# Two-layer graph block with layer norm in raw Bass: adjacency read once, bit-packed in SBUF, second propagation overlapped with the first

A Trainium2 kernel in raw Bass, reviewed for correctness before it was run.

## The reference

~~~python
import numpy as np
import jax
import jax.numpy as jnp
def _softmax(x, axis=-1):
    return jax.nn.softmax(x, axis=axis)
def _gelu(x):
    return jax.nn.gelu(x, approximate=True)
def _silu(x):
    return jax.nn.silu(x)
def _sigmoid(x):
    return jax.nn.sigmoid(x)
def _layernorm(x, axis=-1, eps=1e-05):
    m = jnp.mean(x, axis=axis, keepdims=True)
    v = jnp.var(x, axis=axis, keepdims=True)
    return (x - m) / jnp.sqrt(v + eps)
def _scatter_add(tgt, idx, src, axis=0):
    return tgt.at[idx].add(src)
def _segment_sum(src, seg, n):
    return jax.ops.segment_sum(src, seg, n)
kernel_name = 'mk_adj_preln_d1_adj_r2_b011e8'
def setup_inputs(seed: int=0):
    np.random.seed(seed)
    _w = jnp.asarray
    def _rec_inputs():
        import jax
        import jax.numpy as jnp
        _gk = jax.random.key(seed)
        x = -0.0005207 + 1.001 * jax.random.normal(jax.random.fold_in(_gk, 1), (8192, 128), jnp.float32)
        _a = jax.random.bernoulli(jax.random.fold_in(_gk, 2), 0.00195312, (8192, 8192))
        _af = _a.astype(jnp.float32)
        adj = _af
        return (x, adj)
    x, adj = _rec_inputs()
    def _L0_gnn_setup():
        import jax, jax.numpy as jnp
        import numpy as np
        N = 8192
        U = 128
        AVG_DEGREE = 32
        key = jax.random.key(seed)
        kx, ka, kw = jax.random.split(key, 3)
        x = jax.random.normal(kx, (N, U), dtype=jnp.float32)
        adj = (jax.random.uniform(ka, (N, N)) < AVG_DEGREE / N).astype(jnp.float32)
        W = jax.random.normal(kw, (U, U), dtype=jnp.float32) * 0.05
        b = jnp.zeros((U,), dtype=jnp.float32)
        return {'x': x, 'adj': adj, 'W': W, 'b': b}
    _L0_gnn_all = _L0_gnn_setup()
    _L0_gnn_in = {k: v for k, v in _L0_gnn_all.items() if k in ('W', 'b')}
    del _L0_gnn_all
    return {'x': x, 'adj': adj, 'L0_gnn_W': _L0_gnn_in['W'], 'L0_gnn_b': _L0_gnn_in['b']}
def reference(x, adj, L0_gnn_W, L0_gnn_b):
    import jax
    import jax.numpy as jnp
    def _L0_gnn_ref(x, adj, W, b):
        import jax, jax.numpy as jnp
        import numpy as np
        N = 8192
        U = 128
        AVG_DEGREE = 32
        adj = jax.lax.stop_gradient(adj)
        neigh1 = adj @ x
        x1 = jax.nn.swish(neigh1 @ W + b)
        neigh2 = adj @ x1
        x2 = jax.nn.swish(neigh2 @ W + b)
        return x2
    h = jnp.maximum(_layernorm(x, axis=-1), 0.0)
    x = x + _L0_gnn_ref(h, adj, L0_gnn_W, L0_gnn_b)
    return x
_drawn_inputs = setup_inputs
def setup_inputs(seed=0):
    import zlib
    import numpy as np
    out = dict(_drawn_inputs(seed))
    spreads = {'L0_gnn_b': (0.0, 0.1)}
    factors = {}
    for name, (base, spread) in spreads.items():
        noise = np.random.default_rng([zlib.crc32(name.encode()), seed]).standard_normal(out[name].shape)
        drawn = base * np.exp(spread * noise) if base else spread * noise
        out[name] = jnp.asarray(drawn.astype(out[name].dtype))
    for name, factor in factors.items():
        out[name] = (out[name] * factor).astype(out[name].dtype)
    return out
~~~

## The kernel

A first version; none has passed the check yet.

The kernel computes the pre-norm, both adjacency products with their swish layers, and the residual, while reading the 256 MiB adjacency from HBM only once. Each chunk becomes fp8 for the first product and is folded to one bit per entry in SBUF. The second product unpacks those bits in units as soon as the x1 rows they need exist, so most of it runs beside the later row blocks. Activations are split into high and low fp16 parts for accuracy, and a tail finishes the units that depend on the last stage and adds x.

~~~python
from contextlib import ExitStack
import concourse.bass as bass
from concourse import mybir
P = 128
N = 8192
U = 128
KT = N // P
NB = 512
RB = N // NB
TPB = NB // P
TPC = 4
CHUNK = TPC * NB
CH = KT // TPC
GT = 8
GR = KT // GT
SLOTS = 4
F8_SLOTS = 4
NS = 4
RPS = RB // NS
WORDS = NB // 4
ONE8 = 2.0
PART_SCALE = 256.0
UNSCALE = 1.0 / (ONE8 * PART_SCALE)
LIMIT = 32768.0
EPS = 1e-5
LN_PIECES = 4
LN_T = KT // LN_PIECES
HALVES_AFTER = {0: [], 1: [2, 5], 2: [0, 1, 3, 4, 5, 6], 3: [0, 1, 2, 3, 3, 4, 5, 6, 6, 7]}
def sums_of(stage):
    if stage == 0:
        return []
    return [[(k, stage - 1) for k in range(stage)]] + [[(stage - 1, n)] for n in range(stage - 1)]
def units_of(stage):
    return [unit for one in sums_of(stage) for unit in one]
UNIT_BASE = [RPS * sum(len(units_of(s)) for s in range(stage)) for stage in range(NS + 1)]
COPY_BASE = [RPS * max(stage - 1, 0) for stage in range(NS + 1)]
ADD_BASE = [RPS * sum(max(s - 1, 0) for s in range(stage)) for stage in range(NS + 1)]
def packed_slot(k, n):
    if n < NS - 1:
        return n * NS + k
    return [packed_slot(0, 0), packed_slot(1, 0), packed_slot(0, 1), packed_slot(1, 1)][k]
def graph_block(nc, x, adj, w, b, out):
    f32, f16, f8 = mybir.dt.float32, mybir.dt.float16, mybir.dt.float8e4
    u32 = mybir.dt.uint32
    ALU = mybir.AluOpType
    ACT = mybir.ActivationFunctionType
    AX = mybir.AxisListType
    x_v = x.rearrange("(p t) u -> p t u", t=KT)
    out_v = out.rearrange("(p t) u -> p t u", t=KT)
    ctx = ExitStack()
    with ctx:
        def sb(name, shape, dt):
            return ctx.enter_context(nc.sbuf_tensor(name, shape, dt))
        def pb(name):
            return ctx.enter_context(nc.psum_tensor(name, [P, NB], f32))
        def sem(name):
            return ctx.enter_context(nc.semaphore(name))
        ring = sb("adj_ring", [P, SLOTS, CHUNK], f32)
        x_all = ring[:, :, :].rearrange("p s (t u) -> p (s t) u", u=U)
        f8ring = sb("f8_ring", [P, F8_SLOTS, GT * NB], f8)
        packed = sb("packed", [P, 12, 2, RPS, WORDS], u32)
        x_stage = packed[:, 4:12].rearrange("p a b c w -> p (a b c w)").bitcast(f32)\
            .rearrange("p (t u) -> p t u", u=U)
        h_hi = sb("h_hi", [P, KT, U], f16)
        h_lo = sb("h_lo", [P, KT, U], f16)
        x1_hi = sb("x1_hi", [P, KT, U], f16)
        x1_lo = sb("x1_lo", [P, KT, U], f16)
        acc = sb("acc", [P, RB - RPS, NB], f32)
        unpacked = sb("unpacked", [P, 2, GT, 2, WORDS], u32)
        folded = sb("folded", [P, 4 * WORDS], u32)
        w_sb = sb("w_sb", [P, U], f32)
        b_sb = sb("b_sb", [P, U], f32)
        neigh = sb("neigh", [P, NB], f32)
        act = neigh
        stats = sb("stats", [P, LN_T, 6], f32)
        ln_a = sb("ln_a", [P, LN_T], f32)
        ln_b = sb("ln_b", [P, LN_T], f32)
        ln_c = sb("ln_c", [P, LN_T], f32)
        ln_r = sb("ln_r", [P, LN_T], f32)
        ln_n = sb("ln_n", [P, LN_T], f32)
        strays = sb("strays", [P, RB * CH], f32)
        tops = sb("tops", [P, RB], f32)
        found = sb("found", [P, 4], f32)
        ones = sb("ones", [P, 1], f32)
        flag = sb("flag", [1, 1], u32)
        neigh_t = [f8ring[:, i].bitcast(f32)[:, 0:NB] for i in range(2)]
        act_t = [f8ring[:, 2 + i].bitcast(f32)[:, 0:NB] for i in range(2)]
        bank_first = pb("bank_first")
        bank_z = pb("bank_z")
        bank_sum = [pb(f"bank_sum{i}") for i in range(3)]
        bank_flag = pb("bank_flag")
        x_loaded = [sem(f"x_loaded{i}") for i in range(LN_PIECES)]
        w_loaded = sem("w_loaded")
        chunk_loaded = [sem(f"chunk_loaded{i}") for i in range(SLOTS)]
        f8_made = sem("f8_made")
        chunk_checked = sem("chunk_checked")
        pack_steps = sem("pack_steps")
        ln_steps = sem("ln_steps")
        ln_vars = sem("ln_vars")
        ln_roots = sem("ln_roots")
        ln_scales = sem("ln_scales")
        h_full = sem("h_full")
        h_high = sem("h_high")
        h_ready = sem("h_ready")
        groups_done = sem("groups_done")
        neigh_copied = sem("neigh_copied")
        z_summed = sem("z_summed")
        z_biased = sem("z_biased")
        act_done = sem("act_done")
        x1_high = sem("x1_high")
        x1_ready = sem("x1_ready")
        unit_unpacked = sem("unit_unpacked")
        unit_used = sem("unit_used")
        acc_copied = sem("acc_copied")
        acc_added = sem("acc_added")
        residual_added = sem("residual_added")
        x_reloaded = sem("x_reloaded")
        out_stored = sem("out_stored")
        flag_steps = sem("flag_steps")
        flag_summed = sem("flag_summed")
        flag_ready = sem("flag_ready")
        def f8_tile(group_slot, t):
            return f8ring[:, group_slot, t * NB:(t + 1) * NB]
        def unit_tile(slot, half, t):
            return unpacked[:, slot, t, half, :].bitcast(f8)
        def tiles(buf, rb):
            return buf[:, bass.ds(rb * TPB, TPB), :]
        def as_tiles(buf):
            return buf.rearrange("p (t u) -> p t u", u=U)
        def settled(eng, count):
            return count if isinstance(count, int) else eng.snap(count)
        def unit_slot(unit_in_stage, stage):
            return unit_in_stage % 2 if stage < NS else (unit_in_stage + 1) % 2
        def halves_at(stage, group):
            found_halves = []
            where = [(s, i, len(one)) for s, one in enumerate(sums_of(stage)) for i in range(len(one))]
            for q, g in enumerate(HALVES_AFTER[stage]):
                if g == group:
                    s, i, n = where[q // 2]
                    found_halves.append((q // 2, q % 2, i == 0 and q % 2 == 0, i == n - 1 and q % 2 == 1, s))
            return found_halves
        def stages(eng, body):
            body(0, 0)
            with eng.Fori(1, RPS) as r:
                body(0, r)
            for stage in range(1, NS):
                with eng.Fori(0, RPS) as r:
                    body(stage, r)
        block = ctx.enter_context(nc.Block())
        @block.sync
        def _(sp):
            for i in range(LN_PIECES):
                sp.dma_start(x_stage[:, i * LN_T:(i + 1) * LN_T, :],
                             x_v[:, i * LN_T:(i + 1) * LN_T, :]).then_inc(x_loaded[i], 16)
                if i == 0:
                    sp.dma_start(ring[:, 0, :], adj[0, 0]).then_inc(chunk_loaded[0], 16)
                    sp.dma_start(w_sb[:, :], w).then_inc(w_loaded, 16)
                    sp.dma_start(b_sb[:, :], b.partition_broadcast(P)).then_inc(w_loaded, 16)
                    sp.dma_start(ring[:, 1, :], adj[0, 1]).then_inc(chunk_loaded[1], 16)
            def loads(stage, r):
                first = stage == 0 and isinstance(r, int)
                rb = r + RPS * stage
                for c in range(CH):
                    if first and c < 2:
                        continue
                    if not (first and c < SLOTS):
                        sp.wait_ge(chunk_checked, rb * CH + (c - SLOTS + 1))
                    sp.dma_start(ring[:, c % SLOTS, :], adj[rb, c]).then_inc(chunk_loaded[c % SLOTS], 16)
            stages(sp, loads)
            sp.wait_ge(chunk_checked, RB * CH)
            sp.dma_start(x_all, x_v).then_inc(x_reloaded, 16)
            def stores(n, t):
                sp.wait_ge(residual_added, t + 1)
                sp.dma_start(tiles(out_v, n), tiles(x_all, n)).then_inc(out_stored, 16)
            with sp.Fori(0, RPS) as i:
                stores(i + (RB - RPS), i)
            with sp.Fori(0, RB - RPS) as i:
                stores(i, i + RPS)
            sp.wait_ge(out_stored, 16 * RB)
        @block.scalar
        def _(sc):
            def ln_piece(i):
                part = x_stage[:, i * LN_T:(i + 1) * LN_T, :]
                sc.wait_ge(ln_vars, i + 1)
                nc.scalar.activation(ln_c[:, :], ln_b[:, :], ACT.Sqrt).then_inc(ln_roots, 1)
                sc.wait_ge(ln_scales, i + 1)
                for t in range(LN_T):
                    last = nc.scalar.activation(part[:, t, :], part[:, t, :], ACT.Relu,
                                                bias=ln_n[:, t:t + 1], scale=ln_r[:, t:t + 1])
                last.then_inc(h_full, 1)
                sc.wait_ge(h_full, i + 1)
                nc.scalar.activation(h_hi[:, i * LN_T:(i + 1) * LN_T, :], part, ACT.Copy)\
                  .then_inc(h_high, 1)
            def copy_neigh(done):
                sc.wait_ge(groups_done, done * GR)
                sc.wait_ge(x1_ready, done - 1)
                nc.scalar.activation(neigh[:, :], bank_first[:, :], ACT.Copy, scale=UNSCALE)\
                  .then_inc(neigh_copied, 1)
            def swish(done):
                sc.wait_ge(z_biased, done)
                nc.scalar.activation(act[:, :], act[:, :], ACT.Silu).then_inc(act_done, 1)
            def row_block(stage, r):
                first = stage == 0 and isinstance(r, int)
                rb = r + RPS * stage
                for g in range(GR):
                    if first and g % 2 == 0:
                        ln_piece(g // 2)
                    if not (first and g < F8_SLOTS):
                        sc.wait_ge(groups_done, rb * GR + (g - F8_SLOTS + 1))
                        sc.wait_ge(pack_steps, rb * (3 * GR) + (3 * (g - F8_SLOTS) + 1))
                    for half in range(2):
                        c = 2 * g + half
                        loaded = settled(sc, rb * (16 * CH // SLOTS) + 16 * (c // SLOTS + 1))
                        sc.wait_ge(chunk_loaded[c % SLOTS], 16)
                        sc.wait_ge(chunk_loaded[c % SLOTS], loaded)
                        nc.scalar.activation(f8ring[:, g % F8_SLOTS, half * CHUNK:(half + 1) * CHUNK],
                                             ring[:, c % SLOTS, :], ACT.Copy, scale=ONE8,
                                             saturate=False).then_inc(f8_made, 1)
                    if g == 0 and not first:
                        copy_neigh(rb)
                    if g == 2 and not first:
                        swish(rb)
                if stage:
                    sc.wait_ge(unit_used, r * len(units_of(stage)) + (UNIT_BASE[stage] + stage))
                    nc.scalar.activation(acc[:, bass.ds(r + RPS * (stage - 1), 1), :], bank_sum[0][:, :],
                                         ACT.Copy, scale=UNSCALE).then_inc(acc_copied, 1)
            stages(sc, row_block)
            copy_neigh(RB)
            swish(RB)
            def tail_swish(e, t):
                sc.wait_ge(z_biased, t + (RB + 1))
                nc.scalar.activation(act_t[e % 2], act_t[e % 2], ACT.Silu).then_inc(act_done, 1)
            with sc.Fori(0, RPS // 2) as i:
                for e in range(2):
                    t = i * 2 + e
                    sc.wait_ge(unit_used, t * NS + (UNIT_BASE[NS] + NS))
                    sc.wait_ge(z_summed, t + (RB - 1))
                    nc.scalar.activation(neigh_t[e], bank_sum[e][:, :], ACT.Copy, scale=UNSCALE)\
                      .then_inc(acc_copied, 1)
                    if e == 1:
                        tail_swish(0, i * 2)
                tail_swish(1, i * 2 + 1)
            with sc.Fori(0, (RB - RPS) // 4) as i:
                for e in range(4):
                    tail_swish(e, i * 4 + (e + RPS))
        @block.vector
        def _(ve):
            def ln_piece(i):
                part = x_stage[:, i * LN_T:(i + 1) * LN_T, :]
                steps = [i * 7]
                def link(instruction):
                    instruction.then_inc(ln_steps, 1)
                    steps[0] += 1
                    ve.wait_ge(ln_steps, steps[0])
                ve.wait_ge(x_loaded[i], 16)
                if i:
                    ve.wait_ge(h_full, i)
                for t in range(LN_T):
                    last = nc.vector.bn_stats(stats[:, t, :], part[:, t, :])
                link(last)
                nc.vector.tensor_tensor(ln_a[:, :], stats[:, :, 1], stats[:, :, 4], ALU.subtract)
                nc.vector.tensor_tensor(ln_n[:, :], stats[:, :, 1], stats[:, :, 4], ALU.add)
                link(nc.vector.tensor_tensor(ln_b[:, :], stats[:, :, 2], stats[:, :, 5], ALU.add))
                link(nc.vector.scalar_tensor_tensor(out=ln_a[:, :], in0=ln_a[:, :], scalar=0.25, in1=ln_a[:, :],
                                                    op0=ALU.mult, op1=ALU.mult))
                link(nc.vector.scalar_tensor_tensor(out=ln_b[:, :], in0=ln_b[:, :], scalar=1.0 / U,
                                                    in1=ln_a[:, :], op0=ALU.mult, op1=ALU.add))
                nc.vector.tensor_scalar(ln_b[:, :], ln_b[:, :], EPS, None, ALU.add).then_inc(ln_vars, 1)
                ve.wait_ge(ln_roots, i + 1)
                link(nc.vector.reciprocal(ln_r[:, :], ln_c[:, :]))
                link(nc.vector.tensor_scalar(ln_r[:, :], ln_r[:, :], PART_SCALE, None, ALU.mult))
                link(nc.vector.scalar_tensor_tensor(out=ln_n[:, :], in0=ln_n[:, :], scalar=-0.5,
                                                    in1=ln_r[:, :], op0=ALU.mult, op1=ALU.mult))
                ve.sem_inc(ln_scales, 1)
            def ln_low(i):
                ve.wait_ge(h_high, i + 1)
                s = slice(i * LN_T, (i + 1) * LN_T)
                nc.vector.tensor_tensor(h_lo[:, s, :], x_stage[:, s, :], h_hi[:, s, :], ALU.subtract)\
                  .then_inc(h_ready, 1)
            def check(rb, c):
                ve.wait_ge(f8_made, rb * CH + (c + 1))
                word = ring[:, c % SLOTS, :]
                nc.vector.scalar_tensor_tensor(out=word, in0=word, scalar=1.0, in1=word,
                                               op0=ALU.is_equal, op1=ALU.not_equal,
                                               accum_out=strays[:, bass.ds(rb * CH + c, 1)])\
                  .then_inc(chunk_checked, 1)
            def pack(stage, r, rb, g):
                src = f8ring[:, g % F8_SLOTS, :].bitcast(u32)
                done = rb * (3 * GR) + 3 * g
                def fold(to, high, low, shift, by):
                    nc.vector.scalar_tensor_tensor(out=to, in0=high, scalar=by, in1=low, op0=shift,
                                                   op1=ALU.bitwise_or).then_inc(pack_steps, 1)
                if not (isinstance(done, int) and done == 0):
                    ve.wait_ge(pack_steps, done)
                fold(folded[:, :], src[:, 4 * WORDS:], src[:, :4 * WORDS], ALU.logical_shift_right, 4)
                ve.wait_ge(pack_steps, done + 1)
                fold(folded[:, :2 * WORDS], folded[:, 2 * WORDS:], folded[:, :2 * WORDS], ALU.logical_shift_right, 2)
                ve.wait_ge(pack_steps, done + 2)
                fold(packed[:, packed_slot(g // 2, stage), g % 2, bass.ds(r, 1), :],
                     folded[:, WORDS:2 * WORDS], folded[:, :WORDS], ALU.logical_shift_left, 1)
            def unpack(unit, slot, free, k, n, r):
                ve.wait_ge(unit_used, free)
                src = packed[:, packed_slot(k, n), :, bass.ds(r, 1), :]
                for t in range(GT):
                    down = 4 * (t // 4) + 2 * (t // 2 % 2)
                    shift = (ALU.logical_shift_right, down - t % 2) if down >= t % 2 else \
                        (ALU.logical_shift_left, 1)
                    last = nc.vector.tensor_scalar(unpacked[:, slot, t, :, :], src, shift[1], 0x40404040,
                                                   shift[0], ALU.bitwise_and)
                last.then_inc(unit_unpacked, 1)
            def bias(done, to, bank):
                ve.wait_ge(z_summed, done)
                nc.vector.tensor_tensor(as_tiles(to), as_tiles(bank),
                                        b_sb[:, None, :].broadcast_to([P, TPB, U]), ALU.add)\
                  .then_inc(z_biased, 1)
            def split_x1(done):
                ve.wait_ge(act_done, done)
                last = done - 1
                nc.vector.tensor_scalar(tiles(x1_hi, last), as_tiles(act[:, :]), PART_SCALE, None, ALU.mult,
                                        ALU.max, accum_out=tops[:, bass.ds(last, 1)]).then_inc(x1_high, 1)
                ve.wait_ge(x1_high, done)
                nc.vector.scalar_tensor_tensor(out=tiles(x1_lo, last), in0=as_tiles(act[:, :]),
                                               scalar=PART_SCALE, in1=tiles(x1_hi, last),
                                               op0=ALU.mult, op1=ALU.subtract).then_inc(x1_ready, 1)
            def row_block(stage, r):
                first = stage == 0 and isinstance(r, int)
                rb = r + RPS * stage
                units = units_of(stage)
                def unpacks(behind):
                    for u, (k, n) in enumerate(units):
                        if HALVES_AFTER[stage][2 * u] - 1 == behind:
                            index = r * len(units) + (UNIT_BASE[stage] + u)
                            unpack(index, unit_slot(u, stage), index if u == 0 else index - 1, k, n, r)
                if stage:
                    ve.wait_ge(pack_steps, 3 * GR * RPS * stage)
                unpacks(-1)
                if first:
                    ln_piece(0)
                    ln_low(0)
                for g in range(GR):
                    check(rb, 2 * g)
                    check(rb, 2 * g + 1)
                    pack(stage, r, rb, g)
                    if first and g % 2 == 1 and g < GR - 1:
                        ln_piece(g // 2 + 1)
                        ln_low(g // 2 + 1)
                    if g == 1 and not first:
                        bias(rb, act[:, :], bank_z[:, :])
                    if g == 2 and not first:
                        split_x1(rb)
                    unpacks(g)
                for m in range(stage - 1):
                    ve.wait_ge(unit_used, r * len(units) + (UNIT_BASE[stage] + stage + 1 + m))
                    ve.wait_ge(acc_copied, COPY_BASE[stage])
                    ve.wait_ge(acc_added, ADD_BASE[stage])
                    to = acc[:, bass.ds(r + RPS * m, 1), :].rearrange("p a n -> p (a n)")
                    nc.vector.scalar_tensor_tensor(out=to, in0=bank_sum[1 + m][:, :], scalar=UNSCALE,
                                                   in1=to, op0=ALU.mult, op1=ALU.add)\
                      .then_inc(acc_added, 1)
            nc.vector.memset(ones[:, :], 1.0).then_inc(flag_steps, 1)
            stages(ve, row_block)
            bias(RB, act[:, :], bank_z[:, :])
            ve.wait_ge(pack_steps, 3 * GR * RB)
            def tail_unpack(t_units, unit, k, n, r):
                index = unit + UNIT_BASE[NS]
                unpack(index, unit_slot(t_units, NS), index - 1, k, n, r)
            def residual(e, t, n):
                ve.wait_ge(act_done, t + (RB + 1))
                to = tiles(x_all, n)
                nc.vector.tensor_tensor(to, as_tiles(act_t[e % 2]), to, ALU.add)\
                  .then_inc(residual_added, 1)
            def tail_bias(e, t):
                bias(t + (RB + 1), act_t[e % 2], (bank_z if e % 2 == 0 else bank_first)[:, :])
            with ve.Fori(0, RPS // 2) as i:
                for e in range(2):
                    for k in range(NS):
                        tail_unpack(k, i * (2 * NS) + (e * NS + k), k, NS - 1, i * 2 + e)
                        if e == 1 and k == 1:
                            tail_bias(0, i * 2)
                        if e == 1 and k == 2:
                            residual(0, i * 2, i * 2 + (RB - RPS))
                tail_bias(1, i * 2 + 1)
                residual(1, i * 2 + 1, i * 2 + (RB - RPS + 1))
            def tail_sum(e, j):
                ve.wait_ge(unit_used, j + (UNIT_BASE[NS] + NS * RPS + 1))
                ve.wait_ge(z_summed, j + (RB + RPS - 1))
                nc.vector.scalar_tensor_tensor(out=neigh_t[e % 2], in0=bank_sum[e % 2][:, :], scalar=UNSCALE,
                                               in1=acc[:, bass.ds(j, 1), :].rearrange("p a n -> p (a n)"),
                                               op0=ALU.mult, op1=ALU.add).then_inc(acc_added, 1)
            ve.wait_ge(acc_added, ADD_BASE[NS])
            for m in range(NS - 1):
                ve.wait_ge(acc_copied, COPY_BASE[NS])
                for e in range(RPS):
                    j = m * RPS + e
                    tail_unpack(j, RPS * NS + j, NS - 1, m, e)
                    if e >= 1:
                        tail_sum(e - 1, j - 1)
                    if e >= 2:
                        tail_bias(e - 2, j - 2 + RPS)
                        residual(e - 2, j - 2 + RPS, j - 2)
                tail_sum(3, m * RPS + 3)
                for e in (2, 3):
                    tail_bias(e, m * RPS + e + RPS)
                    residual(e, m * RPS + e + RPS, m * RPS + e)
            def step(n, instruction):
                instruction.then_inc(flag_steps, 1)
                ve.wait_ge(flag_steps, n + 1)
            step(1, nc.vector.tensor_scalar(tops[:, :], tops[:, :], LIMIT, None, ALU.is_gt, ALU.add,
                                            accum_out=found[:, 0:1]))
            step(2, nc.vector.tensor_scalar(strays[:, :], strays[:, :], 1.0, None, ALU.mult, ALU.add,
                                            accum_out=found[:, 1:2]))
            step(3, nc.vector.tensor_tensor(found[:, 2:3], found[:, 0:1], found[:, 1:2], ALU.add))
            ve.wait_ge(flag_summed, 1)
            nc.vector.tensor_scalar(flag[:, :], bank_flag[0:1, 0:1], 0.0, None, ALU.not_equal)\
              .then_inc(flag_ready, 1)
        @block.tensor
        def _(pe):
            def z_product(done, source, bank):
                for t in range(TPB):
                    last = nc.tensor.matmul(bank[:, t * U:(t + 1) * U], source[:, t * P:(t + 1) * P],
                                            w_sb[:, :], start=True, stop=True)
                last.then_inc(z_summed, 1)
            def unit_half(k, half, slot, bank, starts, ends):
                for t in range(GT):
                    tile = (2 * k + half) * GT + t
                    for part in (x1_hi, x1_lo):
                        last = nc.tensor.matmul(bank[:, :], part[:, tile, :], unit_tile(slot, half, t),
                                                start=starts and t == 0 and part is x1_hi,
                                                stop=ends and t == GT - 1 and part is x1_lo)
                return last
            def row_block(stage, r):
                first = stage == 0 and isinstance(r, int)
                rb = r + RPS * stage
                for g in range(GR):
                    if g == 0 and not first:
                        pe.wait_ge(neigh_copied, rb)
                    for t in range(GT):
                        if t % TPC == 0:
                            made = settled(pe, rb * CH + (2 * g + t // TPC + 1))
                            pe.wait_ge(h_ready, g // 2 + 1)
                            pe.wait_ge(f8_made, made)
                        for part in (h_hi, h_lo):
                            last = nc.tensor.matmul(bank_first[:, :], part[:, g * GT + t, :],
                                                    f8_tile(g % F8_SLOTS, t),
                                                    start=g == 0 and t == 0 and part is h_hi,
                                                    stop=g == GR - 1 and t == GT - 1 and part is h_lo)
                    last.then_inc(groups_done, 1)
                    if g == 0 and not first:
                        if stage == 0:
                            pe.wait_ge(w_loaded, 32)
                        if not (isinstance(rb, int)):
                            pe.wait_ge(z_biased, rb - 1)
                        z_product(rb, neigh, bank_z)
                    for unit, half, starts, ends, s in halves_at(stage, g):
                        k = units_of(stage)[unit][0]
                        index = r * len(units_of(stage)) + (UNIT_BASE[stage] + unit)
                        if starts and s == 0:
                            pe.wait_ge(acc_copied, r + COPY_BASE[stage])
                        if starts and s > 0:
                            pe.wait_ge(acc_added, r * (stage - 1) + ADD_BASE[stage])
                        if half == 0:
                            there = settled(pe, index + 1)
                            pe.wait_ge(x1_ready, (k + 1) * RPS)
                            pe.wait_ge(unit_unpacked, there)
                        last = unit_half(k, half, unit_slot(unit, stage), bank_sum[s], starts, ends)
                        if half == 1:
                            last.then_inc(unit_used, 1)
            stages(pe, row_block)
            pe.wait_ge(neigh_copied, RB)
            pe.wait_ge(z_biased, RB - 1)
            z_product(RB, neigh, bank_z)
            def tail_unit(place, unit, k, bank, starts, ends):
                there = settled(pe, unit + (UNIT_BASE[NS] + 1))
                pe.wait_ge(x1_ready, (k + 1) * RPS)
                pe.wait_ge(unit_unpacked, there)
                for half in range(2):
                    last = unit_half(k, half, unit_slot(place, NS), bank, starts and half == 0,
                                     ends and half == 1)
                last.then_inc(unit_used, 1)
            def tail_z(e, t):
                pe.wait_ge(z_biased, t + (RB - 1))
                z_product(t, neigh_t[e % 2], bank_z if e % 2 == 0 else bank_first)
            pe.wait_ge(acc_added, ADD_BASE[NS])
            with pe.Fori(0, RPS // 2) as i:
                for e in range(2):
                    pe.wait_ge(acc_copied, i * 2 + (COPY_BASE[NS] + e - 1))
                    for k in range(NS):
                        tail_unit(k, i * (2 * NS) + (e * NS + k), k, bank_sum[e], k == 0, k == NS - 1)
                        if e == 1 and k == 0:
                            pe.wait_ge(acc_copied, i * 2 + (COPY_BASE[NS] + 1))
                            tail_z(0, i * 2)
                pe.wait_ge(acc_copied, i * 2 + (COPY_BASE[NS] + 2))
                tail_z(1, i * 2 + 1)
            pe.wait_ge(acc_copied, COPY_BASE[NS] + RPS)
            with pe.Fori(0, (RB - RPS) // 4) as i:
                for e in range(4):
                    j = i * 4 + e
                    pe.wait_ge(acc_added, j + (ADD_BASE[NS] - 1))
                    tail_unit(e, i * 4 + (NS * RPS + e), NS - 1, bank_sum[e % 2], True, True)
                    if e:
                        pe.wait_ge(acc_added, j + ADD_BASE[NS])
                        tail_z(e - 1, i * 4 + (e - 1 + RPS))
                pe.wait_ge(acc_added, i * 4 + (ADD_BASE[NS] + 4))
                tail_z(3, i * 4 + (3 + RPS))
            pe.wait_ge(flag_steps, 4)
            nc.tensor.matmul(bank_flag[0:1, 0:1], found[:, 2:3], ones[:, :], start=True, stop=True)\
              .then_inc(flag_summed, 1)
def kernel(x, adj, L0_gnn_W, L0_gnn_b):
    import numpy as np
    import concourse.bacc as bacc
    from concourse.bass_utils import run_bass_kernel_spmd
    x, w, b = (np.ascontiguousarray(a) for a in (x, L0_gnn_W, L0_gnn_b))
    blocks = np.asarray(adj).reshape(P, RB, TPB, P, CH, TPC).transpose(1, 4, 3, 5, 2, 0)
    adj_blocks = np.ascontiguousarray(blocks).reshape(RB, CH, P, CHUNK)
    nc = bacc.Bacc("TRN2", target_bir_lowering=False, num_devices=1)
    arrays = {"x_dram": x, "adj_dram": adj_blocks, "w_dram": w, "b_dram": b}
    args = [nc.dram_tensor(name, a.shape, mybir.dt.from_np(a.dtype), kind="ExternalInput").ap()
            for name, a in arrays.items()]
    out = nc.dram_tensor("out_dram", x.shape, mybir.dt.float32, kind="ExternalOutput").ap()
    graph_block(nc, *args, out)
    r = run_bass_kernel_spmd(nc, [arrays], core_ids=[0])
    return r.results[0]["out_dram"]
~~~

## The check

The check is the build for the chip, then a run in the instruction-level simulator with its race detector on. The run must end, and the outputs must be finite and agree with the reference within bounds. The ways it can end:

A. it passes
B. a data race: two accesses to the same memory (SBUF, PSUM or DRAM) that nothing orders, a PSUM bank conflict among them
C. a semaphore race: a wait that different increments can meet, or an increment or clear that is not ordered with a wait and can change what the wait sees
D. deadlock or hang: instructions wait on each other for ever, whether the build finds the cycle, the simulator stops, or the run times out
E. NaN or inf turns up in an output or on the way
F. wrong values: finite, but they differ from the reference by more than the check allows
G. a read of memory that was never written or still holds another tile's data, or an access out of bounds
H. the build refuses the kernel: no space, an operand or instruction that the hardware rules do not allow, or a check of the builder such as low-precision accumulation
I. the chip stops the program with an error

## The review, before the run

**Space.** The large buffers are ring 32, f8ring 16, packed 48, h/x1 64, acc 24 and unpacked 16 KiB. With the small ones the total is about 206.8 KiB per partition. The Trainium skill's SBUF page gives about 208 KiB usable on trn2, so it fits narrowly. Six PSUM banks are used.

**Layout.** Row `p*64+t` matches `x_v`, the `adj_blocks` transpose and the x1 tile index. Safe.

**Adjacency ring.** Loads wait `chunk_checked` for chunk c-4, and check waits `f8_made`. Each `chunk_loaded` semaphore has one DMA in flight, 64 counts per row. Safe.

**f8ring.** Scalar waits `groups_done` and the first fold of the slot's previous group (`rb*24-11` at g=0). Safe.

**Layer norm.** Seven links per piece match `i*7`. The `ln_vars`, `ln_roots`, `ln_scales`, `h_full` and `h_high` handshakes close. `x_stage` overlays slots 4 to 11, which stage 0 does not pack. The variance algebra is right.

**Units in stages 1 to 3.** `UNIT_BASE` is [0,0,4,16,36]. The alternating slots agree with the `free` waits. `COPY_BASE` is [0,0,4,8,12] and `ADD_BASE` is [0,0,0,4,12], which agree with the copies and adds. Stage 3 reuses packed slots 0, 1, 4 and 5 only after their last reader.

**bank_first, bank_z and neigh/act.** They are ordered by `neigh_copied`, `z_summed`, `z_biased` and `x1_ready`. The first tail wait on `acc_copied` is only 11, but `neigh_copied` 16 comes from a later Scalar instruction and covers copy 12.

**x1_ready, least trusted.** Only `split_x1` increments it, and its only call is `if g == 2 and not first: split_x1(rb)`.
- Row rb splits the x1 of row block rb-1. Stage 0 gives 3 calls (r=1..3) and stages 1 to 3 give 12, so the count stops at 15.
- After the stages Vector runs `bias(RB, act[:, :], bank_z[:, :])` and then `ve.wait_ge(pack_steps, 3 * GR * RB)`. Scalar does `swish(RB)`, but nothing splits that result.
- x1 tiles 60 to 63 and `tops[:, 15]` are never written.
- In the tail `tail_unit` waits `pe.wait_ge(x1_ready, (k + 1) * RPS)`. For k=3 that is 16, which never arrives.

**Tracing the stop.**
- PE finishes units 36, 37 and 38 (`unit_used` = 39) and blocks at k=3 of the first trip.
- Vector unpacks e=0 and e=1,k=0 (needs 39), then blocks at e=1,k=1, which needs 40.
- Scalar waits `unit_used` 40 for its first tail copy.
- SP waits `residual_added` 1. No engine can move.

**Faults behind it.**
- `x_reloaded` is incremented but never awaited. `residual` reads `x_all` after `act_done` only, so it races with the reload DMA. The first residual comes at e=1,k=2, past the point where Vector stops.
- Unpack shifts the wrong way. The folds place tile 2 at bit 4, tile 4 at bit 2 and tile 1 at bit 7. Unpack shifts right by `down - t % 2` and, for t=1, left by 1. Tile 2 then reads bit 8, which is tile 6 of the next byte, and tile 1 reads tile 3's bit. The values stay 0 or 2.0, so they are finite but wrong. Nothing compares them before the stop.

**Build risk.** Some operands differ in rank, such as `packed[..., bass.ds(r, 1), :]` as [P,1,128] against [P,128]. The matmuls mix fp16 with fp8. These may be accepted, but no line here proves it.

**Numerics.** 256-scaled hi/lo fp16 with fp32 accumulation is ample.

Chances: A 1%, B 9%, C 2%, D 72%, E 1%, F 3%, G 2%, H 9%, I 1%.

Forecast: D

## The result

The version deadlocked.

~~~text
DeadlockException: Deadlock detected!
simulate(): machine quiescent with 5 timeline(s) still parked — deadlock:
  core 0 I-1367: parked on SemWait { wait: SyncWait { sync_type: semaphore, id: 127, ant_name: Some("unit_used"), wait_mode: sem_ge_reg, wait_value: None, wait_reg: Some("Activation_tmp_1363") }, receive_overhead_ns: 4 }
  core 0 I-4917: parked on SemWait { wait: SyncWait { sync_type: semaphore, id: 125, ant_name: Some("x1_ready"), wait_mode: sem_ge_imm, wait_value: Some(16), wait_reg: None }, receive_overhead_ns: 12 }
  core 0 I-5337: parked on SemWait { wait: SyncWait { sync_type: semaphore, id: 96, ant_name: Some("barrier_Pool_Activation_PE_DVE_SP_gather"), wait_mode: sem_ge_imm, wait_value: Some(4), wait_reg: None }, receive_overhead_ns: 8 }
  core 0 I-5408: parked on SemWait { wait: SyncWait { sync_type: semaphore, id: 130, ant_name: Some("residual_added"), wait_mode: sem_ge_reg, wait_value: None, wait_reg: Some("SP_tmp_639") }, receive_overhead_ns: 0 }
  core 0 I-5555: parked on SemWait { wait: SyncWait { sync_type: semaphore, id: 127, ant_name: Some("unit_used"), wait_mode: sem_ge_reg, wait_value: None, wait_reg: Some("DVE_tmp_3152") }, receive_overhead_ns: 11 }
  The program has branches, so an instruction said to be still to come may never run.
  Core 0: PE is stuck at I-4917 (RegisterAlu, just before kernel.py:427): x1_ready (Sem125) is 15 and must be >= 16. Everything found on this core that adds to it has run; DVE I-2803 (TensorScalarPtr, kernel.py:322) is the last in program order.
  Core 0: PL is stuck at I-5337 (EventSemaphore): barrier_Pool_Activation_PE_DVE_SP_gather (Sem96) is 0 and must be >= 4. SP I-5334 (Drain) would add 1, but comes 12 instructions after I-5408, where SP is stuck; 3 more instructions would add to it.
  Core 0: SP is stuck at I-5408 (FusedRegOps, just before kernel.py:174): residual_added (Sem130) is 0 and must be >= 1. DVE I-3191 (TensorTensor, kernel.py:370) would add 1, but comes 22 instructions after I-5555, where DVE is stuck; 13 more instructions would add to it.
  Core 0: ACT is stuck at I-1367 (RegisterAlu, just before kernel.py:238): unit_used (Sem127) is 39 and must be >= 40. PE I-4842 (Matmult, kernel.py:427) adds 1 on each pass of its loop, and PE is stuck in that loop at I-4917; 11 more instructions would add to it.
  Core 0: DVE is stuck at I-5555 (FusedRegOps, just before kernel.py:308): unit_used (Sem127) is 39 and must be >= 40. PE I-4842 (Matmult, kernel.py:427) adds 1 on each pass of its loop, and PE is stuck in that loop at I-4917; 11 more instructions would add to it.
~~~

## The repair

A later version passed the same check. Against the failing version:

~~~diff
--- before.py
+++ after.py
@@ -116,6 +116,8 @@
         residual_added = sem("residual_added")
         x_reloaded = sem("x_reloaded")
         out_stored = sem("out_stored")
+        scalar_passed = sem("scalar_passed")
+        tensor_passed = sem("tensor_passed")
         flag_steps = sem("flag_steps")
         flag_summed = sem("flag_summed")
         flag_ready = sem("flag_ready")
@@ -127,8 +129,8 @@
             return buf[:, bass.ds(rb * TPB, TPB), :]
         def as_tiles(buf):
             return buf.rearrange("p (t u) -> p t u", u=U)
-        def settled(eng, count):
-            return count if isinstance(count, int) else eng.snap(count)
+        def stand_alone(eng, passed):
+            eng.sem_inc(passed, 1)
         def unit_slot(unit_in_stage, stage):
             return unit_in_stage % 2 if stage < NS else (unit_in_stage + 1) % 2
         def halves_at(stage, group):
@@ -205,14 +207,13 @@
                 for g in range(GR):
                     if first and g % 2 == 0:
                         ln_piece(g // 2)
-                    if not (first and g < F8_SLOTS):
-                        sc.wait_ge(groups_done, rb * GR + (g - F8_SLOTS + 1))
-                        sc.wait_ge(pack_steps, rb * (3 * GR) + (3 * (g - F8_SLOTS) + 1))
                     for half in range(2):
                         c = 2 * g + half
-                        loaded = settled(sc, rb * (16 * CH // SLOTS) + 16 * (c // SLOTS + 1))
-                        sc.wait_ge(chunk_loaded[c % SLOTS], 16)
-                        sc.wait_ge(chunk_loaded[c % SLOTS], loaded)
+                        if half == 0 and not (first and g < F8_SLOTS):
+                            sc.wait_ge(groups_done, rb * GR + (g - F8_SLOTS + 1))
+                            sc.wait_ge(pack_steps, rb * (3 * GR) + (3 * (g - F8_SLOTS) + 1))
+                        sc.wait_ge(chunk_loaded[c % SLOTS], rb * (16 * CH // SLOTS) + 16 * (c // SLOTS + 1))
+                        stand_alone(sc, scalar_passed)
                         nc.scalar.activation(f8ring[:, g % F8_SLOTS, half * CHUNK:(half + 1) * CHUNK],
                                              ring[:, c % SLOTS, :], ACT.Copy, scale=ONE8,
                                              saturate=False).then_inc(f8_made, 1)
@@ -233,12 +234,12 @@
             with sc.Fori(0, RPS // 2) as i:
                 for e in range(2):
                     t = i * 2 + e
+                    if e == 1:
+                        tail_swish(0, i * 2)
                     sc.wait_ge(unit_used, t * NS + (UNIT_BASE[NS] + NS))
                     sc.wait_ge(z_summed, t + (RB - 1))
                     nc.scalar.activation(neigh_t[e], bank_sum[e][:, :], ACT.Copy, scale=UNSCALE)\
                       .then_inc(acc_copied, 1)
-                    if e == 1:
-                        tail_swish(0, i * 2)
                 tail_swish(1, i * 2 + 1)
             with sc.Fori(0, (RB - RPS) // 4) as i:
                 for e in range(4):
@@ -302,11 +303,10 @@
                 ve.wait_ge(unit_used, free)
                 src = packed[:, packed_slot(k, n), :, bass.ds(r, 1), :]
                 for t in range(GT):
-                    down = 4 * (t // 4) + 2 * (t // 2 % 2)
-                    shift = (ALU.logical_shift_right, down - t % 2) if down >= t % 2 else \
-                        (ALU.logical_shift_left, 1)
-                    last = nc.vector.tensor_scalar(unpacked[:, slot, t, :, :], src, shift[1], 0x40404040,
-                                                   shift[0], ALU.bitwise_and)
+                    up = 4 * (t // 4) + 2 * (t // 2 % 2) - t % 2
+                    shift = ALU.logical_shift_left if up >= 0 else ALU.logical_shift_right
+                    last = nc.vector.tensor_scalar(unpacked[:, slot, t, :, :], src, abs(up), 0x40404040,
+                                                   shift, ALU.bitwise_and)
                 last.then_inc(unit_unpacked, 1)
             def bias(done, to, bank):
                 ve.wait_ge(z_summed, done)
@@ -360,12 +360,14 @@
             nc.vector.memset(ones[:, :], 1.0).then_inc(flag_steps, 1)
             stages(ve, row_block)
             bias(RB, act[:, :], bank_z[:, :])
+            split_x1(RB)
             ve.wait_ge(pack_steps, 3 * GR * RB)
             def tail_unpack(t_units, unit, k, n, r):
                 index = unit + UNIT_BASE[NS]
                 unpack(index, unit_slot(t_units, NS), index - 1, k, n, r)
             def residual(e, t, n):
                 ve.wait_ge(act_done, t + (RB + 1))
+                ve.wait_ge(x_reloaded, 16)
                 to = tiles(x_all, n)
                 nc.vector.tensor_tensor(to, as_tiles(act_t[e % 2]), to, ALU.add)\
                   .then_inc(residual_added, 1)
@@ -432,13 +434,13 @@
                 first = stage == 0 and isinstance(r, int)
                 rb = r + RPS * stage
                 for g in range(GR):
-                    if g == 0 and not first:
-                        pe.wait_ge(neigh_copied, rb)
                     for t in range(GT):
                         if t % TPC == 0:
-                            made = settled(pe, rb * CH + (2 * g + t // TPC + 1))
                             pe.wait_ge(h_ready, g // 2 + 1)
-                            pe.wait_ge(f8_made, made)
+                            if g == 0 and t == 0 and not first:
+                                pe.wait_ge(neigh_copied, rb)
+                            pe.wait_ge(f8_made, rb * CH + (2 * g + t // TPC + 1))
+                            stand_alone(pe, tensor_passed)
                         for part in (h_hi, h_lo):
                             last = nc.tensor.matmul(bank_first[:, :], part[:, g * GT + t, :],
                                                     f8_tile(g % F8_SLOTS, t),
@@ -454,14 +456,14 @@
                     for unit, half, starts, ends, s in halves_at(stage, g):
                         k = units_of(stage)[unit][0]
                         index = r * len(units_of(stage)) + (UNIT_BASE[stage] + unit)
-                        if starts and s == 0:
-                            pe.wait_ge(acc_copied, r + COPY_BASE[stage])
-                        if starts and s > 0:
-                            pe.wait_ge(acc_added, r * (stage - 1) + ADD_BASE[stage])
                         if half == 0:
-                            there = settled(pe, index + 1)
                             pe.wait_ge(x1_ready, (k + 1) * RPS)
-                            pe.wait_ge(unit_unpacked, there)
+                            pe.wait_ge(unit_unpacked, index + 1)
+                            if starts and s == 0:
+                                pe.wait_ge(acc_copied, r + COPY_BASE[stage])
+                            if starts and s > 0:
+                                pe.wait_ge(acc_added, r * (stage - 1) + ADD_BASE[stage])
+                            stand_alone(pe, tensor_passed)
                         last = unit_half(k, half, unit_slot(unit, stage), bank_sum[s], starts, ends)
                         if half == 1:
                             last.then_inc(unit_used, 1)
@@ -469,10 +471,12 @@
             pe.wait_ge(neigh_copied, RB)
             pe.wait_ge(z_biased, RB - 1)
             z_product(RB, neigh, bank_z)
-            def tail_unit(place, unit, k, bank, starts, ends):
-                there = settled(pe, unit + (UNIT_BASE[NS] + 1))
+            def tail_unit(place, unit, k, bank, starts, ends, emptied=None, count=0):
                 pe.wait_ge(x1_ready, (k + 1) * RPS)
-                pe.wait_ge(unit_unpacked, there)
+                pe.wait_ge(unit_unpacked, unit + (UNIT_BASE[NS] + 1))
+                if emptied is not None:
+                    pe.wait_ge(emptied, count)
+                stand_alone(pe, tensor_passed)
                 for half in range(2):
                     last = unit_half(k, half, unit_slot(place, NS), bank, starts and half == 0,
                                      ends and half == 1)
@@ -483,9 +487,9 @@
             pe.wait_ge(acc_added, ADD_BASE[NS])
             with pe.Fori(0, RPS // 2) as i:
                 for e in range(2):
-                    pe.wait_ge(acc_copied, i * 2 + (COPY_BASE[NS] + e - 1))
                     for k in range(NS):
-                        tail_unit(k, i * (2 * NS) + (e * NS + k), k, bank_sum[e], k == 0, k == NS - 1)
+                        tail_unit(k, i * (2 * NS) + (e * NS + k), k, bank_sum[e], k == 0, k == NS - 1,
+                                  acc_copied if k == 0 else None, i * 2 + (COPY_BASE[NS] + e - 1))
                         if e == 1 and k == 0:
                             pe.wait_ge(acc_copied, i * 2 + (COPY_BASE[NS] + 1))
                             tail_z(0, i * 2)
@@ -495,8 +499,8 @@
             with pe.Fori(0, (RB - RPS) // 4) as i:
                 for e in range(4):
                     j = i * 4 + e
-                    pe.wait_ge(acc_added, j + (ADD_BASE[NS] - 1))
-                    tail_unit(e, i * 4 + (NS * RPS + e), NS - 1, bank_sum[e % 2], True, True)
+                    tail_unit(e, i * 4 + (NS * RPS + e), NS - 1, bank_sum[e % 2], True, True,
+                              acc_added, j + (ADD_BASE[NS] - 1))
                     if e:
                         pe.wait_ge(acc_added, j + ADD_BASE[NS])
                         tail_z(e - 1, i * 4 + (e - 1 + RPS))
~~~

## Which parts matter

Each of these was run through the same check:

- only the part of the repair at lines 240 to 309 (from `if e == 1:`) of the failing version: deadlocked, as before
- only the part of the repair at lines 363 to 369 (from `ve.wait_ge(pack_steps, 3 * GR * RB)`) of the failing version: deadlocked, as before
- the repair without its part at lines 240 to 309 (from `if e == 1:`) of the failing version: failed with a data race ("RaceCondition: Single-core race (core 0) / READ(f8_ring) without proper synchronization with prior op WRITE(f8_ring) which is DVE instruction #1160, but this READ is only synchronized with DVE instructions through #1159. / Prior Instruction I-3229 : DVE TensorTensor wait:S[z_summed]>=R[DVE_tmp_3226] out=[dt.float32@f8_ring_set+3072:[[4096, 128], [1, 512]]] in=[dt.float32@bank_first_set:[[512, 128], [1, 512]], dt.float32@b_sb_set:[[128, 128], [0, 4], [1, 128]]] op=AluOpType.add  update:S[z_biased]++1")
- the repair without its part at lines 363 to 369 (from `ve.wait_ge(pack_steps, 3 * GR * RB)`) of the failing version: deadlocked, as before

## Why

**The fault.** `x1_ready` is incremented only by the second instruction of `split_x1`. The only call is `if g == 2 and not first: split_x1(rb)`, and row block `rb` there splits the result of row block `rb - 1`.

Stage 0 makes 3 calls (r = 1 to 3) and stages 1 to 3 make 12, so the count ends at 15. After the stages, Vector runs `bias(RB, act[:, :], bank_z[:, :])` and Scalar runs `swish(RB)`, but nothing splits that last block. `tail_unit` waits `pe.wait_ge(x1_ready, (k + 1) * RPS)`, which is 16 for k = 3.

**How the message comes about.** In the first tail trip PE finishes units 36, 37 and 38, so `unit_used` is 39, and stops at k = 3. No later instruction on any engine supplies the count. The tool says the same: "Everything found on this core that adds to it has run".

The other engines wait behind PE:
- Scalar's first tail copy waits `unit_used` 40.
- Vector has unpacked e = 0 and e = 1, k = 0. At e = 1, k = 1 it also waits for 40.
- SP's first store waits `residual_added` 1, whose increment comes later in Vector's code.
- The Pool engine (PL) waits at the closing barrier.

**What removes it.** The added `split_x1(RB)` brings the count to 16. This is a cure: it also writes x1 tiles 60 to 63 and `tops[:, 15]`, which the tail reads. Lowering the wait to 15 would let PE read unwritten tiles (not run). The repair without lines 363 to 369 still deadlocks, so that part is necessary.

**Why that part alone deadlocks.** Counting the code shows a second cycle behind the first. The message of that run is not printed.
- Vector's `residual(0, ...)` at e = 1, k = 2 waits `act_done` 17, and comes before its unpack of unit 43.
- Scalar's wait for `unit_used` 44 comes before the `tail_swish(0, i * 2)` that would make `act_done` 17.
- PE can reach only 43, because unit 43 needs the unpack that Vector has not reached.

Moving `tail_swish(0, i * 2)` ahead of Scalar's waits breaks this cycle.

**The race run.** The move is an insertion before line 236 and a deletion at 240 to 241. By the printed range, the repair without lines 240 to 309 keeps both calls. Silu then runs twice on `act_t[0]`, and the extra increment takes `act_done` to 18 early.

`residual(1, ...)` waits for 18, so it may read `act_t[1]` with nothing ordering it after Vector's own `tail_bias(1, ...)`. The reported earlier write, to f8_ring + 3072 from `bank_first`, is that bias. The tool does not name the reader, so this part is inference. The run is an effect of cutting the move in two and does not test the original order.

**Separate from the deadlock.**
- The unpack shift change corrects wrong bits. The folds leave tile 2 at bit 4 and tile 1 at bit 7, and the old shifts went the opposite way. No run reached a comparison with them.
- The `x_reloaded` wait orders `residual` after the reload DMA. No run shows that race.

**Not settled.** No run isolates `stand_alone`, the removal of `settled` or the reordered waits. `split_x1(RB)` plus the swish move alone was not run.

## On a chip

Yes: PE would wait for a sixteenth increment that no instruction makes, so the kernel would never finish. This rests on the code's counts and on the Trainium skill's page "Debugging Trainium Hangs", which lists unsatisfiable semaphore waits among the causes of hangs; no run on a chip is shown.

## The review in hindsight

The review named the cause and the letter. The step that decided it was counting calls rather than reading waits: "Stage 0 gives 3 calls (r=1..3) and stages 1 to 3 give 12, so the count stops at 15", set against the 16 that k=3 needs. Its trace of the stop (39 units used, Scalar and Vector at 40, SP at 1) agrees with the tool's lines for PE, ACT, DVE and SP; it does not mention the Pool engine.

There is one real flaw, in the list of faults behind the stop. The review placed the first residual: "The first residual comes at e=1,k=2, past the point where Vector stops." It used that only for the reload race and did not follow the wait `ve.wait_ge(act_done, t + (RB + 1))`.

That value, 17, comes from `tail_swish(0, i * 2)`, which Scalar reaches only after waiting `unit_used` 44. Unit 43 needs the unpack that Vector performs after that residual. The second cycle was therefore visible before any run, and supplying the missing split together with the `x_reloaded` wait, and nothing else, still deadlocked.

## What to carry to other kernels

When a loop handles the previous trip's result, count the calls over all trips and check that the code after the loop handles the last one. Compare the total increments with the largest value any wait asks for. A deadlock can hide another: after adding the missing increment, follow each engine's later waits in code order, since here the part of the repair with that addition still deadlocked when run by itself. When a call is moved, test the insertion and the deletion together; leaving one half out can create a fault of its own.
